# A change to a kernel

A Trainium2 kernel in raw Bass. Each change is traced through the code before it is run; then its result is given, and at the end why.

## The inputs

From the reference program:

~~~python
kernel_name = 'mk_conv_attn_hybrid_d4_conv_nchw128_r4_ca248a'
~~~

The reference program's inputs, by name, type and shape:

~~~text
x: float32 [16, 32, 16, 16]
L0_conv_A: float32 [16, 16]
L0_conv_Bm: float32 [16, 64]
L0_conv_Cm: float32 [64, 16]
L0_conv_D: float32 [64]
L0_conv_W_in: float32 [64, 32]
L0_conv_b_in: float32 [64]
L0_conv_W_out: float32 [32, 64]
L0_conv_b_out: float32 [32]
L0_conv_gamma: float32 [32]
L0_conv_beta: float32 [32]
L1_conv_w1: float32 [16, 32]
L1_conv_b1: float32 [16]
L1_conv_a1: float32 []
L1_conv_w2: float32 [16, 32]
L1_conv_b2: float32 [16]
L1_conv_a2: float32 []
L1_conv_wa: float32 [32, 32]
L1_conv_ba: float32 [32]
L1_conv_aa: float32 []
L2_attn_wq: float32 [32, 32]
L2_attn_wk: float32 [32, 32]
L2_attn_wv: float32 [32, 32]
L2_attn_wo: float32 [32, 32]
L2_attn_lora_A_q: float32 [8, 32]
L2_attn_lora_B_q: float32 [32, 8]
L2_attn_lora_A_k: float32 [8, 32]
L2_attn_lora_B_k: float32 [32, 8]
L2_attn_lora_A_v: float32 [8, 32]
L2_attn_lora_B_v: float32 [32, 8]
L2_ffn_W: float32 [32, 32]
L2_ffn_V: float32 [32, 32]
L2_ffn_gamma: float32 [32]
L2_ffn_beta: float32 [32]
L3_attn_fwd_in_proj: float32 [32, 164]
L3_attn_fwd_conv_w: float32 [96, 4]
L3_attn_fwd_conv_b: float32 [96]
L3_attn_fwd_A_log: float32 [4]
L3_attn_fwd_dt_bias: float32 [4]
L3_attn_fwd_D: float32 [4]
L3_attn_fwd_norm_w: float32 [64]
L3_attn_fwd_out_proj: float32 [64, 32]
L3_attn_bwd_in_proj: float32 [32, 164]
L3_attn_bwd_conv_w: float32 [96, 4]
L3_attn_bwd_conv_b: float32 [96]
L3_attn_bwd_A_log: float32 [4]
L3_attn_bwd_dt_bias: float32 [4]
L3_attn_bwd_D: float32 [4]
L3_attn_bwd_norm_w: float32 [64]
L3_attn_bwd_out_proj: float32 [64, 32]
L3_ffn_ffn_w1: float32 [33, 19, 32, 128]
L3_ffn_ffn_b1: float32 [33, 19, 128]
L3_ffn_ffn_w2: float32 [33, 19, 128, 32]
L3_ffn_ffn_b2: float32 [33, 19, 32]
L3_ffn_wq: float32 [33, 19, 32, 32]
L3_ffn_wk: float32 [33, 19, 32, 32]
L3_ffn_wv: float32 [33, 19, 32, 32]
L3_ffn_wo: float32 [33, 19, 32, 32]
L3_ffn_attn_mask: bool [33, 19]
L3_ffn_ffn_mask: bool [33, 19]
~~~

## The kernel

This version passes the check below. Parts that the changes do not touch are left out, as marked.

~~~python
from contextlib import ExitStack
import numpy as np
import concourse.bass as bass
from concourse import mybir
ALU = mybir.AluOpType
ACT = mybir.ActivationFunctionType
F32 = mybir.dt.float32
BF16 = mybir.dt.bfloat16
U32 = mybir.dt.uint32
I32 = mybir.dt.int32
AX = mybir.AxisListType.X
P = 128
B, C, T = 16, 32, 256
G = P // C
J = B // G
N = J * T
HALF = N // 2
TT = T // P
HEADS = 4
HD = C // HEADS
E2 = 2 * C
NS = 16
PH = E2 // HEADS
K = 4
NB, NOPS, HID = 33, 19, 128
ARENA = 29696
STATES = B * (T + 1)
BANKS = 8
STEP_BANK = HALF // B
assert BANKS * STEP_BANK == T
UNITS = 3 * B
STEPS = (4, 3, 3)
assert np.prod(STEPS) >= NB
EPS = 1e-5
MASKED = -1e30
ROWS = 2 * G * HEADS
WEIGHTS = [
    ("ident", P), ("centre", P), ("avg_by_group", G), ("block", P), ("eps", 1), ("one", 1),
    ("L0_W_in", P), ("L0_BmT", P), ("L0_AT", P), ("L0_Cm", P), ("L0_W_outT", P),
    ("L0_D", 1), ("L0_b_in", 1), ("L0_W_inT", E2), ("L0_beta", 1), ("L0_gamma", 1), ("L0_b_out", 1),
    ("L1_w1T", P), ("L1_w2T", P), ("L1_waT", P),
    ("L1_b1", 1), ("L1_b2", 1), ("L1_ba", 1), ("L1_a1", 1), ("L1_a2", 1), ("L1_aa", 1),
    ("neg_ident", P), ("ones32", C), ("group_mask", G),
    ("L2_wqT", P), ("L2_wkT", P), ("L2_wvT", P),
    ("L2_A_q", P), ("L2_A_k", P), ("L2_A_v", P), ("L2_B_qT", P), ("L2_B_kT", P), ("L2_B_vT", P),
    ("cos", T), ("sin", T), ("head_mask", G * HEADS), ("L2_wo_by_head", C),
    ("F_WT", P), ("F_VT", P), ("F_gamma", 1), ("F_beta", 1), ("avg_g", P),
    ("M_dtW", 2 * ROWS), ("M_dt_bias", 1), ("M_A_log", 1), ("M_sign", 1),
    ("key_rows", G), ("query_ones", G), ("query_rows", HEADS), ("key_minus_ones", HEADS), ("avg_e", 2 * C),
]
for _d in ("fwd", "bwd"):
    WEIGHTS += [(f"{_d}_proj", E2 + 2 * NS), (f"{_d}_taps", E2 + 2 * NS), (f"{_d}_z", 2 * P), (f"{_d}_bx", 1),
                (f"{_d}_bB", 1), (f"{_d}_bC", 1), (f"{_d}_D", 1), (f"{_d}_norm", 1), (f"{_d}_out", 2 * C)]
COL = {}
NW = 0
for _n, _w in WEIGHTS:
    COL[_n] = (NW, _w)
    NW += _w
CONSTS = [("identb", P), ("zeros", P), ("mask_above", P), ("mask_below", P), ("zeros2", P)]
CCOL = {}
NC = 0
for _n, _w in CONSTS:
    CCOL[_n] = (NC, _w)
    NC += _w
def hybrid_block(nc, x, weights, consts, w1, b1, w2, b2, wq, wk, wv, wo, attn_mask, ffn_mask, out):
    with ExitStack() as ctx:
        def sb(name, shape, dt=F32):
            return ctx.enter_context(nc.sbuf_tensor(name, shape, dt))
        class Signals(dict):
            def __missing__(self, what):
                self[what] = ctx.enter_context(nc.semaphore("s_" + what.replace(" ", "_")))
                return self[what]
        s = Signals()
        class Chain:
            def __init__(self, eng, sem):
                self.eng, self.sem, self.n = eng, sem, 0
            def __call__(self, ins):
                self.n += 1
                ins.then_inc(self.sem, 1)
                self.eng.wait_ge(self.sem, self.n)
        ps = ctx.enter_context(nc.psum_tensor("ps", [P, 8, HALF], F32))
        wsb = sb("wsb", [P, NW])
        csb = sb("csb", [P, NC], BF16)
        def W(name, rows=P):
            at, w = COL[name]
            return wsb[0:rows, at:at + w]
        def CB(name, rows=P):
            at, w = CCOL[name]
            return csb[0:rows, at:at + w]
        def CB_pair(first, second):
            assert CCOL[first][0] + CCOL[first][1] == CCOL[second][0]
            return csb[:, CCOL[first][0]:CCOL[second][0] + CCOL[second][1]]
        def banks(a, b):
            return ps[:, a:b, :].rearrange("p a b -> p (a b)")
        X = sb("X", [P, N])
        xc = sb("xc", [P, N])
        sq = sb("sq", [P, N])
        sigma = sb("sigma", [P, J * TT * G])
        xn = sb("xn", [P, N])
        u_w = sb("u_w", [P, P])
        g1 = sb("g1", [P, P])
        g2 = sb("g2", [P, P])
        d_wout = sb("d_wout", [E2, P])
        z_b = sb("z_b", [E2, 1])
        u_b = sb("u_b", [P, 1])
        o_b = sb("o_b", [P, 1])
        bn6 = sb("bn6", [P, J, 6])
        mv = sb("mv", [P, J, 2])
        rstd = sb("rstd", [P, J])
        prob = sb("prob", [P, 2, 3 * HALF])
        prob6 = prob[:].rearrange("p a (b c) -> p (a b) c", c=HALF)
        oat = sb("oat", [P, N])
        lora = sb("lora", [P, 3, P])
        den = sb("den", [P, N])
        vt = sb("vt", [P, J * TT, P])
        arena = sb("arena", [P, ARENA])
        states = arena[:, ARENA - STATES:].rearrange("p (g j t) -> p g j t", g=G, j=J)
        class Arena:
            def __init__(self):
                self.at = 0
            def __call__(self, *dims):
                n = int(np.prod(dims))
                v = arena[:, self.at:self.at + n]
                self.at += n
                assert self.at <= ARENA - STATES
                names = " ".join("abcd"[:len(dims)])
                if len(dims) == 1:
                    return v
                return v.rearrange(f"p ({names}) -> p {names}", **dict(zip("abcd", dims)))
        at = Arena()
        pr = at(3, N)
        pm = at(3, N)
        e2z = at(G, J, T)
        by_query1 = at(3, HALF)
        softmax1 = at(3, 4, TT)
        at = Arena()
        wqkv = sb("wqkv", [P, 3, P])
        wrot = sb("wrot", [P, 2, P])
        qk = at(2, N)
        qrs = at(N)
        kz = at(G * HEADS, J, T)
        by_query = at(3, HALF)
        softmax = at(3, 4, HEADS)
        nm = sb("nm", [P, 2, P], BF16)
        fst = sb("fst", [P, 8])
        at = Arena()
        xs = at(J, G, T + K - 1)
        wx = at(2, E2)
        wbc = at(2, 2, C)
        wout = at(2, 2 * C)
        xf = at(J, 2 * T)
        xdt = at(J * TT, G, HEADS, 2 * PH)
        bp = at(N)
        cp = at(N)
        bz = at(G, J, T)
        drow = bz.rearrange("p a b c -> p a (b c)")
        dtt = at(J * TT, 2 * ROWS)
        zf = at(J, 2 * T)
        yg = at(J, 2 * T)
        decay = at(3, HALF)
        gram = at(3, HALF)
        cs = at(J, T + 1)
        c3 = sb("c3", [P, J, T + 1], BF16)
        by_token = sb("by_token", [P, HEADS * N], BF16)
        low = lambda t: t.bitcast(BF16).rearrange("p (a n) -> p a n", n=N)
        key_side = ((low(xc[:]), low(sq[:])), (low(den[:]), low(vt[:].rearrange("p a b -> p (a b)"))))
        prob_flat = prob[:].rearrange("p a b -> p (a b)")
        query_side = (by_token[:].rearrange("p (h n) -> p h n", h=HEADS), low(prob_flat[:, 0:2 * N]))
        projected = prob_flat[:, 2 * N:3 * N]
        xr = x.rearrange("(j g) c h w -> (g c) j (h w)", g=G)
        Xj = X[:].rearrange("p (j t) -> p j t", j=J)
        def halves(t):
            return [t[:, h * HALF:(h + 1) * HALF] for h in range(2)]
        def norm_tensor(pe, n):
            for h in range(2):
                pe.wait_ge(s["X ready"], n + 1)
                nc.tensor.matmul(ps[:, h, :], W("centre"), halves(X)[h], start=True, stop=True).then_inc(s["centred"], 1)
            for h in range(2):
                pe.wait_ge(s["squares"], 2 * n + h + 1)
                for jt in range(h * 4, h * 4 + 4):
                    mm = nc.tensor.matmul(ps[:, 6 + h, jt * G:(jt + 1) * G], sq[:, jt * P:(jt + 1) * P], W("avg_by_group"),
                                          start=True, stop=True)
                mm.then_inc(s["variance"], 1)
            for h in range(2):
                pe.wait_ge(s["1/sigma"], 2 * n + h + 1)
                for jt in range(h * 4, h * 4 + 4):
                    mm = nc.tensor.matmul(ps[:, 2 + h, (jt % 4) * P:(jt % 4 + 1) * P],
                                          sq[:, jt * P:(jt + 1) * P], W("ident"),
                                          start=True, stop=True)
                mm.then_inc(s["1/sigma rows"], 1)
        def norm_vector(dve, n):
            for h in range(2):
                dve.wait_ge(s["squares"], 2 * n + h + 1)
                nc.vector.tensor_copy(halves(xc)[h], ps[:, h, :]).then_inc(s["centred copy"], 1)
            for h in range(2):
                dve.wait_ge(s["sigma"], 2 * n + h + 1)
                cols = sigma[:, h * 4 * G:(h + 1) * 4 * G]
                nc.vector.reciprocal(cols, cols).then_inc(s["1/sigma by token"], 1)
                dve.wait_ge(s["1/sigma by token"], 2 * n + h + 1)
                nc.vector.tensor_copy(halves(sq)[h].rearrange("p (a c) -> p a c", c=C),
                                      cols.unsqueeze(2).to_broadcast([P, 4 * G, C])).then_inc(s["1/sigma"], 1)
            for h in range(2):
                dve.wait_ge(s["1/sigma rows"], 2 * n + h + 1)
                dve.wait_ge(s["centred copy"], 2 * n + h + 1)
                nc.vector.tensor_tensor(halves(xn)[h], halves(xc)[h], ps[:, 2 + h, :], ALU.mult).then_inc(s["normalised"], 1)
        def norm_scalar(act, n):
            act.preload_act_table(ACT.Sqrt)
            for h in range(2):
                act.wait_ge(s["centred"], 2 * n + h + 1)
                nc.scalar.activation(halves(sq)[h], ps[:, h, :], ACT.Square).then_inc(s["squares"], 1)
            for h in range(2):
                act.wait_ge(s["variance"], 2 * n + h + 1)
                cols = slice(h * 4 * G, (h + 1) * 4 * G)
                nc.scalar.activation(sigma[:, cols], ps[:, 6 + h, cols], ACT.Sqrt, bias=W("eps")).then_inc(s["sigma"], 1)
        xnj = xn[:].rearrange("p (j t) -> p j t", j=J)
        def bank_fill(n, k, g, rows, w_in):
            mm = nc.tensor.matmul(ps[0:rows, k, g * P:(g + 1) * P], w_in[:, C * g:C * g + rows],
                                  xnj[:, :, STEP_BANK * k:STEP_BANK * (k + 1)], start=(g == 0), stop=True, skip_group_check=True)
            if g == G - 1:
                mm.then_inc(s["bank filled"], 1)
        def bank_out(k, g, rows, w_out):
            mm = nc.tensor.matmul(ps[C * g:C * g + C, k, 0:P], w_out, states[0:rows, g, :, STEP_BANK * k + 1:STEP_BANK * (k + 1) + 1],
                                  start=True, stop=True)
            if g == G - 1:
                mm.then_inc(s["bank out"], 1)
        def step_columns(k, rows, t):
            return ps[0:rows, k, :].rearrange("p (b t) -> p b t", t=STEP_BANK)[:, :, t]
        def recur_tensor(pe, n, rows, w_in, w_state, w_out):
            for t in range(T):
                k, r = t // STEP_BANK, t % STEP_BANK
                if r == 0 and n == 0:
                    pe.wait_ge(s["bank biased"], k + 1)
                if t > 0:
                    pe.wait_ge(s["state"], n * T + t)
                nc.tensor.matmul(step_columns(k, rows, r), w_state, states[0:rows, :, :, t].rearrange("p g j -> p (g j)"),
                                 start=False, stop=True, skip_group_check=True).then_inc(s["pre-state"], 1)
                if k > 0 and r in (4, 7, 10, 13):
                    bank_out(k - 1, (r - 4) // 3, rows, w_out)
                if k < BANKS - 1 and r in (17, 20, 23, 26):
                    if n == 0 and k + 1 == 6 and r == 17:
                        pe.wait_ge(s["L0 skip added"], 2)
                    if n == 1 and STEP_BANK * (k + 1) == P and r == 17:
                        pe.wait_ge(s["F input"], 2)
                    bank_fill(n, k + 1, (r - 17) // 3, rows, w_in)
            pe.wait_ge(s["state"], (n + 1) * T)
            for g in range(G):
                bank_out(BANKS - 1, g, rows, w_out)
        def recur_scalar(act, n, rows, func):
            for t in range(T):
                act.wait_ge(s["pre-state"], n * T + t + 1)
                nc.scalar.activation(states[0:rows, :, :, t + 1].rearrange("p g j -> p (g j)"),
                                     step_columns(t // STEP_BANK, rows, t % STEP_BANK), func).then_inc(s["state"], 1)
        def add_bank_out(dve, n, k):
            dve.wait_ge(s["bank out"], BANKS * n + k + 1)
            cols = Xj[:, :, STEP_BANK * k:STEP_BANK * (k + 1)]
            return nc.vector.tensor_tensor(cols, cols, ps[:, k, 0:P].rearrange("p (j t) -> p j t", j=J), ALU.add)
        def gate(dve, link, d, j):
            dve.wait_ge(s["M products"], 3 * B * d + 12 * (j + 1))
            link(nc.vector.scalar_tensor_tensor(yg[:, j, :], xf[:, j, :], W(("fwd", "bwd")[d] + "_D"), ps[:, 6 + j % 2, :],
                                                ALU.mult, ALU.add))
            dve.wait_ge(s["M z"], 4 * (d + 1))
            nc.vector.tensor_tensor(yg[:, j, :], yg[:, j, :], zf[:, j, :], ALU.mult).then_inc(s["M y"], 1)
        def decay_part(link, d, part):
            rows, dst = cs[ROWS * d:ROWS * (d + 1), :, :], c3[ROWS * part:ROWS * (part + 1), :, :]
            link(nc.vector.tensor_copy(dst, rows))
            if part < 2:
                link(nc.vector.tensor_tensor(rows, rows, dst, ALU.subtract))
        def decay_operand(d, k):
            sums = c3[:, :, 1 - d:1 - d + T]
            if k < G:
                return nc.vector.tensor_scalar(key_side[d][k // 2][:, k % 2, :].rearrange("p (j t) -> p j t", j=J), sums,
                                               W("key_rows")[:, k:k + 1], W("query_ones")[:, k:k + 1], ALU.mult, ALU.add)
            h = k - G
            return nc.vector.tensor_scalar(query_side[d][:, h, :].rearrange("p (j t) -> p j t", j=J), sums,
                                           W("query_rows")[:, h:h + 1], W("key_minus_ones")[:, h:h + 1], ALU.mult, ALU.add)
        at = Arena()
        w1z = at(G, HID)
        w1s = at(HID)
        w4 = at(4, C)
        wbd = at(4, P)
        hidden = at(2 * G, HALF)
        rq = at(2, N)
        rkz = at(G, J, T)
        rmb = at(J * TT * G)
        w2s = at(C)
        b1s = at(1)
        b2s = at(1)
        h0 = sb("h0", [C, C])
        best = sb("best", [1, 8])
        op_at = sb("op_at", [1, 8], U32)
        masks = sb("masks", [1, 2, NB * NOPS], I32)
        flags = prob[0:1].rearrange("p a b -> p (a b)")[:, 0:(NB + 1) * NOPS].rearrange("p (n o) -> p n o", n=NB + 1)
        skipped = sb("skipped", [1, NOPS])
        acting = sb("acting", [1, (NB + 1) * NOPS], I32)
        rnm = nm[0:J * TT * G]
        def routed(name, eng, attention, feed_forward, pick=None):
            count = [eng.alloc_register(f"n_{what}") for what in ("pick", "attention", "ffn")]
            for r in count:
                eng.reg_mov(r, 0)
            op, at, use_a, use_f = (eng.alloc_register(r) for r in ("op", "block", "attention_mask", "ffn_mask"))
            eng.wait_ge(s["op picked"], 1)
            eng.reg_load(op, op_at[0:1, 0:1])
            eng.reg_load(at, acting[0:1, bass.ds(nc.s_assert_within(eng.snap(op), 0, NOPS - 1), 1)])
            def step():
                i = nc.s_assert_within(eng.snap(at), 0, NB - 1)
                o = nc.s_assert_within(eng.snap(op), 0, NOPS - 1)
                at_op = nc.s_assert_within(i * NOPS + o, 0, NB * NOPS - 1)
                eng.reg_load(use_a, masks[0:1, 0, bass.ds(at_op, 1)])
                eng.reg_load(use_f, masks[0:1, 1, bass.ds(at_op, 1)])
                with eng.If_ne(use_a, 0):
                    attention(i, o, eng.snap(count[1]))
                    eng.reg_add(count[1], count[1], 1)
                eng.reg_add(count[0], count[0], 1)
                with eng.If_ne(use_f, 0):
                    feed_forward(i, o, eng.snap(count[2]), eng.snap(count[0]))
                    eng.reg_add(count[2], count[2], 1)
                if pick is not None:
                    with eng.If_eq(use_f, 0):
                        pick(eng.snap(count[0]))
                eng.wait_ge(s["op picked"], eng.snap(count[0]) + 1)
                eng.sem_inc(s[name + " saw the pick"], 1)
                eng.reg_load(op, op_at[0:1, 0:1])
                after = nc.s_assert_within(eng.snap(at) * NOPS + NOPS + eng.snap(op), 0, (NB + 1) * NOPS - 1)
                eng.reg_load(at, acting[0:1, bass.ds(after, 1)])
            outer, middle, inner = STEPS
            with eng.Fori(0, outer), eng.If_lt(at, NB), eng.Fori(0, middle), eng.If_lt(at, NB), eng.Fori(0, inner), eng.If_lt(at, NB):
                step()
        M_BLOCKS = (((0, 0), (0, 1), (1, 1)), ((0, 0), (1, 0), (1, 1)))
        block = ctx.enter_context(nc.Block())
        @block.sync
        def _(sp):
            sp.dma_start(Xj, xr).then_inc(s["x loaded"], 16)
            l0 = COL["L1_w1T"][0]
            sp.dma_start(wsb[:, 0:l0], weights[:, 0:l0]).then_inc(s["L0 weights loaded"], 16)
            sp.dma_start(wsb[:, l0:], weights[:, l0:]).then_inc(s["weights loaded"], 16)
            sp.dma_start(csb[:], consts).then_inc(s["consts loaded"], 16)
            sp.dma_start(masks[:, 0, :], attn_mask.rearrange("(a n) o -> a (n o)", a=1)).then_inc(s["masks loaded"], 16)
            sp.dma_start(masks[:, 1, :], ffn_mask.rearrange("(a n) o -> a (n o)", a=1)).then_inc(s["masks loaded"], 16)
            sp.wait_ge(s["M weights"], 1)
            sp.wait_ge(s["normalised"], 8)
            for i in range(K):
                for g in range(G):
                    sp.dma_start(xs[C * i:C * i + C, :, g, K - 1 - i:K - 1 - i + T],
                                 xn[C * g:C * g + C, :].rearrange("p (j t) -> p j t", j=J)).then_inc(s["M stack"], 16)
            sp.wait_ge(s["normalised"], 10)
            def attention(i, op, n):
                for m, w in enumerate((wq, wk, wv, wo)):
                    sp.dma_start(w4[:, m, :], w[bass.ds(i, 1), bass.ds(op, 1), :, :].rearrange("a b c d -> (a b) c d")
                                 .to_broadcast([G, C, C])).then_inc(s["R attention weights"], 16)
            def feed_forward(i, op, n, step):
                at = (bass.ds(i, 1), bass.ds(op, 1))
                sp.dma_start(w1s, w1[at[0], at[1], :, :].rearrange("a b c d -> (a b) c d").to_broadcast([G, C, HID]))\
                    .then_inc(s["R first weights"], 16)
                sp.wait_ge(s["R ffn written"], n * 2)
                sp.dma_start(b1s, b1[at[0], at[1], :].rearrange("a b (c d) -> (a b c) d", d=1)).then_inc(s["R ffn weights"], 16)
                sp.dma_start(w2s, w2[at[0], at[1], :, :].rearrange("a b c d -> (a b c) d")).then_inc(s["R ffn weights"], 16)
                sp.dma_start(b2s, b2[at[0], at[1], :].rearrange("a b (c d) -> (a b) c d", d=1).to_broadcast([G, C, 1]))\
                    .then_inc(s["R ffn weights"], 16)
            routed("sync", sp, attention, feed_forward)
            sp.wait_ge(s["X ready"], 6)
            sp.dma_start(out.rearrange("(j g) c h w -> (g c) j (h w)", g=G), Xj).then_inc(s["stored"], 16)
            sp.wait_ge(s["stored"], 16)
        @block.tensor
        def _(pe):
            pe.wait_ge(s["L0 weights loaded"], 16)
            nc.tensor.matmul(ps[:, 4, 0:P], W("L0_W_in", E2), W("L0_BmT", E2), start=True, stop=True)
            nc.tensor.matmul(ps[:, 4, P:2 * P], W("L0_Cm", E2), W("L0_W_outT", E2), start=True, stop=True)
            nc.tensor.matmul(ps[0:E2, 5, 0:1], W("L0_W_inT", C), W("L0_beta", C), start=True, stop=True).then_inc(s["L0 folds"], 1)
            pe.wait_ge(s["L0 z bias"], 1)
            nc.tensor.matmul(ps[:, 4, 2 * P:3 * P], W("L0_W_in", E2), d_wout[:], start=True, stop=True)
            nc.tensor.matmul(ps[:, 5, 2:3], W("L0_BmT", E2), z_b[:], start=True, stop=True)
            nc.tensor.matmul(ps[:, 5, 1:2], d_wout[:], z_b[:], start=True, stop=True).then_inc(s["L0 folds"], 1)
            norm_tensor(pe, 0)
            pe.wait_ge(s["L0 weights"], 1)
            pe.wait_ge(s["normalised"], 2)
            for g in range(G):
                bank_fill(0, 0, g, NS, u_w[:])
            for h in range(2):
                nc.tensor.matmul(ps[:, 6 + h, :], g2[:], halves(xn)[h], start=True, stop=True).then_inc(s["L0 skip"], 1)
            recur_tensor(pe, 0, NS, u_w[:], W("L0_AT", NS)[:, 0:NS], g1[0:NS, 0:C])
            pe.wait_ge(s["weights loaded"], 16)
            for i, w in enumerate("qkv"):
                mm = nc.tensor.matmul(ps[:, 0, i * P:(i + 1) * P], W("L2_A_" + w, HD), W(f"L2_B_{w}T", HD), start=True, stop=True)
            mm.then_inc(s["lora products"], 1)
            pe.wait_ge(s["gn done"], 1)
            for i, w in enumerate(("L1_w2T", "L1_w1T", "L1_waT")):
                for h in range(2):
                    nc.tensor.matmul(ps[:, 2 * i + h, :], W(w), halves(xn)[h], start=True, stop=True).then_inc(s["L1 proj"], 1)
            queries = pm[:, 1, :].rearrange("p (j t) -> p j t", j=J)
            pe.wait_ge(s["L1 prelu"], 2)
            for b in range(B + 4):
                if b < B:
                    j, g = b // G, b % G
                    if b < G:
                        pe.wait_ge(s["L1 keys"], b + 1)
                    if b >= 3:
                        pe.wait_ge(s["L1 exp"], b - 2)
                    for qt in range(TT):
                        mm = nc.tensor.matmul(ps[:, b % 3, qt * T:(qt + 1) * T], queries[:, j, qt * P:(qt + 1) * P], e2z[:, g, j, :],
                                              start=True, stop=True)
                    mm.then_inc(s["L1 scores"], 1)
                if b == 1:
                    pe.wait_ge(s["L1 prelu"], 3)
                    for jt in range(J * TT):
                        mm = nc.tensor.matmul(ps[:, 6 + jt // 4, (jt % 4) * P:(jt % 4 + 1) * P], pm[:, 2, jt * P:(jt + 1) * P],
                                              W("ident"), is_transpose=True, start=True, stop=True)
                    mm.then_inc(s["values turned"], 1)
                if 2 <= b < B + 2:
                    v = b - 2
                    pe.wait_ge(s["L1 probabilities"], v + 1)
                    if v >= 3:
                        pe.wait_ge(s["L1 turned saved"], v - 2)
                    for i in range(4):
                        mm = nc.tensor.matmul(ps[:, 3 + v % 3, i * P:(i + 1) * P], by_query1[:, v % 3, i * P:(i + 1) * P],
                                              W("ident"), is_transpose=True, start=True, stop=True)
                    mm.then_inc(s["L1 turned"], 1)
                if b >= 7 and b % G == 3:
                    j = (b - 7) // G
                    pe.wait_ge(s["L1 turned saved"], G * (j + 1))
                    pe.wait_ge(s["values by token"], 1)
                    for qt in range(TT):
                        c0 = (j % 2) * T + qt * P
                        for kt in range(TT):
                            for g in range(G):
                                mm = nc.tensor.matmul(ps[C * g:C * g + C, 6 + j // 2, c0:c0 + P], vt[:, j * TT + kt, C * g:C * g + C],
                                                      prob6[:, (j * G + g) % 6, (qt * TT + kt) * P:(qt * TT + kt + 1) * P],
                                                      start=(kt == 0), stop=(kt == TT - 1))
                    mm.then_inc(s["L1 pv"], 1)
            norm_tensor(pe, 1)
            pe.wait_ge(s["L2 weights"], 1)
            pe.wait_ge(s["normalised"], 4)
            for i, w in enumerate((wqkv[:, 1, :], wrot[:, 1, :], wqkv[:, 0, :], wrot[:, 0, :])):
                for h in range(2):
                    mm = nc.tensor.matmul(ps[:, 2 * i + h, :], w, halves(xn)[h], start=True, stop=True)
                mm.then_inc(s["L2 proj"], 1)
            pe.wait_ge(s["L2 rotated"], 1)
            for jt in range(J * TT):
                mm = nc.tensor.matmul(ps[:, jt // 4, (jt % 4) * P:(jt % 4 + 1) * P], xn[:, jt * P:(jt + 1) * P], wqkv[:, 2, :],
                                      start=True, stop=True)
            mm.then_inc(s["L2 proj"], 1)
            pe.wait_ge(s["consts loaded"], 16)
            pe.wait_ge(s["L2 values by token"], 1)
            pe.wait_ge(s["L2 rotated"], 2)
            q = qk[:, 0, :].rearrange("p (j t) -> p j t", j=J)
            for u in range(UNITS + 5):
                if u < UNITS:
                    b, part = u // 3, u % 3
                    j, g = b // G, b % G
                    if b < G and part == 0:
                        pe.wait_ge(s["L2 keys"] if g % 2 else s["L2 keys scalar"], g // 2 + 1)
                    if u >= 3:
                        pe.wait_ge(s["L2 exp"], u - 2)
                    bank = ps[:, part, :]
                    if part == 0:
                        nc.tensor.matmul(bank, CB("identb"), CB("mask_above").unsqueeze(1).to_broadcast([P, HEADS, P]),
                                         start=True, stop=False)
                        for h in range(HEADS):
                            mm = nc.tensor.matmul(bank[:, h * P:(h + 1) * P], q[:, j, 0:P], kz[:, g * HEADS + h, j, 0:P],
                                                  start=False, stop=(h == HEADS - 1))
                    else:
                        for h in range(2):
                            nc.tensor.matmul(bank[:, h * T:(h + 1) * T], q[:, j, P:T],
                                                  kz[:, g * HEADS + 2 * (part - 1) + h, j, :], start=(h == 0), stop=False)
                        mm = nc.tensor.matmul(bank.rearrange("p (h k) -> p h k", h=2)[:, :, P:T], CB("identb"),
                                              CB("mask_above").unsqueeze(1).to_broadcast([P, 2, P]), start=False, stop=True)
                    mm.then_inc(s["L2 scores"], 1)
                if u >= 2 and u - 2 < UNITS:
                    v = u - 2
                    pe.wait_ge(s["L2 probabilities"], v + 1)
# ... lines 470 to 474 left out
                    mm.then_inc(s["L2 turned"], 1)
                if u >= 5 and (u - 5) % 3 == 0 and (u - 5) // 3 < B:
                    b = (u - 5) // 3
                    j, g = b // G, b % G
                    pe.wait_ge(s["L2 turned saved"], 3 * (b + 1))
                    if b >= 2:
                        pe.wait_ge(s["L2 added"], b - 1)
                    for qt, kt in ((0, 0), (1, 0), (1, 1)):
                        for h in range(HEADS):
# ... lines 484 to 487 left out
                    mm.then_inc(s["L2 pv"], 1)
                if u >= 7 and (u - 7) % 3 == 0:
                    b = (u - 7) // 3
                    pe.wait_ge(s["L2 attended"], b + 1)
# ... lines 492 to 498 left out
            nc.tensor.matmul(ps[:, 6, 0:2], W("avg_g"), fst[:, 0:2], start=True, stop=True).then_inc(s["F stats"], 1)
            pe.wait_ge(s["F input"], 1)
            for g in range(G):
                bank_fill(1, 0, g, C, W("ident"))
# ... lines 503 to 508 left out
            def project_x(d):
                off = (K - 1) * d
                for gp in range(2):
                    for h in range(2):
                        for gl in range(2):
                            mm = nc.tensor.matmul(ps[E2 * gl:E2 * (gl + 1), 2 * gp + h, :], wx[:, d, :],
                                                  xs[:, 2 * h:2 * h + 2, 2 * gp + gl, off:off + T], start=True, stop=True)
                        mm.then_inc(s["M x proj"], 1)
            def project_z(d):
                for gp in range(2):
                    for h in range(2):
                        nc.tensor.matmul(ps[:, 2 * gp + h, :], W(("fwd", "bwd")[d] + "_z")[:, gp * P:(gp + 1) * P], halves(xn)[h],
                                         start=True, stop=True).then_inc(s["M z proj"], 1)
            def project_out(d):
                pe.wait_ge(s["M squares"], J * (d + 1))
                for bank, lhs, rhs, done in ((4, W("avg_e"), zf, s["M mean squares"]), (6, wout[:, d, :], yg, s["M out"])):
                    for h in range(2):
                        for gp in range(2):
                            mm = nc.tensor.matmul(ps[2 * C * gp:2 * C * (gp + 1), bank + h, :], lhs,
                                                  rhs[:, 2 * h:2 * h + 2, gp * T:(gp + 1) * T], start=True, stop=True)
                        mm.then_inc(done, 1)
# ... lines 530 to 539 left out
            for d in range(2):
# ... lines 541 to 572 left out
                for n in range(3 * B + 2):
                    if n < 3 * B:
# ... lines 575 to 579 left out
                        if n % 3 == 0:
# ... lines 581 to 584 left out
                            for i, (sk, tq) in enumerate(blocks):
                                mm = nc.tensor.matmul(ps[:, 4 + b % 2, i * P:(i + 1) * P], bz[:, g, j, sk * P:(sk + 1) * P],
                                                      cpj[:, j, tq * P:(tq + 1) * P], start=(i == 0), stop=(i == 2))
                            mm.then_inc(s["M CB"], 1)
                        diag = st_ == tt_
                        if diag:
                            nc.tensor.matmul(ps[:, n % 4, :], CB("identb"),
                                             CB("mask_below" if d == 0 else "mask_above").unsqueeze(1).to_broadcast([P, HEADS, P]),
                                             start=True, stop=False)
                        keys, queries = j * T + st_ * P, j * T + tt_ * P
                        nc.tensor.matmul(ps[:, n % 4, :], key_side[d][g // 2][:, g % 2, keys:keys + P],
                                         query_side[d][:, :, queries:queries + P], start=not diag, stop=True)\
                            .then_inc(s["M exponent"], 1)
                    if n >= 2:
# ... lines 599 to 602 left out
                        last = m % 3 == (d if tt_ == 0 else 2)
                        if m % 12 == 0 and 4 * d + j >= 2:
                            pe.wait_ge(s["M y"], 4 * d + j - 1)
                        pe.wait_ge(s["M gram"], 3 * B * d + m + 1)
                        c0 = (g // 2) * T + tt_ * P
                        y = [ps[E2 * (g % 2) + C * pair:E2 * (g % 2) + C * (pair + 1), 6 + j % 2, c0:c0 + P] for pair in range(2)]
                        for i in range(2):
                            for pair in range(2):
                                h = 2 * pair + i
                                mm = nc.tensor.matmul(y[pair], xdt[:, j * TT + st_, g, h, :], gram[:, m % 3, h * P:(h + 1) * P],
                                                      start=(first and i == 0), stop=(last and i == 1))
                        mm.then_inc(s["M products"], 1)
            project_out(1)
            norm_tensor(pe, 4)
            def attention(i, op, n):
# ... lines 618 to 642 left out
                for b in range(B + 1):
                    if b < B:
# ... lines 645 to 647 left out
                        for kt in range(TT):
                            nc.tensor.matmul(ps[:, b % 4, kt * T:(kt + 1) * T], rkz[:, g, j, kt * P:(kt + 1) * P], q[:, j, :],
                                             start=(kt == 0), stop=False)
                            for qt in range(TT):
                                row = (j * TT + qt) * G + g
                                for part in range(2):
                                    c0 = kt * T + qt * P
                                    mm = nc.tensor.matmul(ps[:, b % 4, c0:c0 + P],
                                                          CB("identb", rows)[:, row:row + 1].to_broadcast([rows, P]),
                                                          rnm[:, part, :], start=False, stop=(kt == 1 and qt == 1 and part == 1))
                        mm.then_inc(s["R scores T"], 1)
                    if b >= 1:
# ... lines 660 to 693 left out
        def _(act):
# ... lines 695 to 724 left out
            def keys_scalar(g):
                for h in range(HEADS):
                    gh = g * HEADS + h
                    ins = nc.scalar.activation(kz[:, gh, :, :].rearrange("p j t -> p (j t)"), qk[:, 1, :], ACT.Copy,
                                               scale=W("head_mask")[:, gh:gh + 1])
                ins.then_inc(s["L2 keys scalar"], 1)
# ... lines 731 to 767 left out
            def gates(d):
                for k in range(4):
                    gp, h = k // 2, k % 2
                    act.wait_ge(s["M z proj"], 4 * d + k + 1)
                    nc.scalar.activation(zf[:, 2 * h:2 * h + 2, gp * T:(gp + 1) * T],
                                         ps[:, k, :].rearrange("p (j t) -> p j t", j=2), ACT.Silu).then_inc(s["M z"], 1)
            def sigmas(d):
                for h in range(2):
                    act.wait_ge(s["M mean squares"], 2 * d + h + 1)
                    nc.scalar.activation(halves(oat)[h], halves(oat)[h] if d == 0 else ps[:, 4 + h, :], ACT.Sqrt, bias=W("eps"))\
                        .then_inc(s["M sigma"], 1)
            def squares(d, j):
                act.wait_ge(s["M y"], J * d + j + 1)
                nc.scalar.activation(zf[:, j, :], yg[:, j, :], ACT.Square).then_inc(s["M squares"], 1)
            gates(0)
            for d in range(2):
# ... lines 784 to 806 left out
                for n in range(3 * B):
# ... lines 808 to 811 left out
                    nc.scalar.activation(decay[:, n % 3, :], ps[:, n % 4, :], ACT.Exp).then_inc(s["M decay"], 1)
                    if n % 12 == 6 and n > 12:
                        squares(d, n // 12 - 1)
                    if d == 1 and n == 2:
                        act.wait_ge(s["M mean squares saved"], 2)
                        sigmas(0)
                        act.preload_act_table(ACT.Exp)
                squares(d, J - 1)
                act.preload_act_table(ACT.Silu if d == 0 else ACT.Sqrt)
            act.wait_ge(s["M forward added"], 1)
            sigmas(1)
            norm_scalar(act, 4)
            def attention(i, op, n):
                for m, dst in enumerate((rq[:, 0, :], rq[:, 1, :], oat[:])):
                    act.wait_ge(s["R proj"], n * 3 + (m + 1))
                    nc.scalar.activation(dst, banks(2 * m, 2 * m + 2), ACT.Copy).then_inc(s["R copied"], 1)
                act.wait_ge(s["R values turned"], n + 1)
                nc.scalar.activation(vt[:].rearrange("p a b -> p (a b)"), banks(6, 8), ACT.Copy).then_inc(s["R values by token"], 1)
                for b in range(B):
                    act.wait_ge(s["R scores T"], n * B + (b + 1))
                    if b >= 2:
                        act.wait_ge(s["R pv"], n * B + (b - 1))
                    nc.scalar.activation(prob[:, b % 2, 0:HALF], ps[:, b % 4, :], ACT.Exp, scale=C ** -0.5).then_inc(s["R exp"], 1)
            def feed_forward(i, op, n, step):
                act.preload_act_table(ACT.Relu)
                act.wait_ge(s["R ffn weights"], n * 48 + 48)
                for k in range(0, 2 * G, 2):
                    act.wait_ge(s["R hidden"], n * 8 + (k + 1))
                    nc.scalar.activation(hidden[:, k, :], ps[:, k % 4, :], ACT.Relu, bias=b1s).then_inc(s["R relu scalar"], 1)
            routed("scalar", act, attention, feed_forward)
        @block.vector
        def _(dve):
            link = Chain(dve, s["vector step"])
            dve.wait_ge(s["x loaded"], 16)
            nc.vector.memset(states[:, :, :, 0:1], 0.0).then_inc(s["X ready"], 1)
            dve.wait_ge(s["L0 weights loaded"], 16)
            nc.vector.tensor_scalar(d_wout[:], W("L0_W_outT", E2), W("L0_D", E2), None, ALU.mult).then_inc(s["L0 d_wout"], 1)
            dve.wait_ge(s["L0 folds"], 1)
            nc.vector.tensor_tensor(z_b[:], W("L0_b_in", E2), ps[0:E2, 5, 0:1], ALU.add).then_inc(s["L0 d_wout"], 1)
            dve.wait_ge(s["L0 d_wout"], 2)
            nc.vector.scalar_tensor_tensor(u_w[:], ps[:, 4, 0:P], W("L0_gamma"), W("block"), ALU.mult, ALU.mult)
            nc.vector.tensor_tensor(g1[:], W("block"), ps[:, 4, P:2 * P], ALU.mult).then_inc(s["L0 z bias"], 1)
            dve.wait_ge(s["L0 folds"], 2)
            nc.vector.scalar_tensor_tensor(g2[:], ps[:, 4, 2 * P:3 * P], W("L0_gamma"), W("block"), ALU.mult, ALU.mult)
            nc.vector.tensor_copy(u_b[:], ps[:, 5, 2:3])
            nc.vector.tensor_tensor(o_b[:], W("L0_b_out"), ps[:, 5, 1:2], ALU.add).then_inc(s["L0 weights"], 1)
            norm_vector(dve, 0)
            def bias_bank(k):
                dve.wait_ge(s["bank filled"], k + 1)
                nc.vector.tensor_scalar(ps[0:NS, k, :], ps[0:NS, k, :], u_b[0:NS], None, ALU.add).then_inc(s["bank biased"], 1)
            bias_bank(0)
            for h in range(2):
                dve.wait_ge(s["L0 skip"], h + 1)
                nc.vector.scalar_tensor_tensor(halves(X)[h], ps[:, 6 + h, :], o_b[:], halves(X)[h], ALU.add, ALU.add)\
                    .then_inc(s["L0 skip added"], 1)
            dve.wait_ge(s["L0 skip added"], 2)
            bias_bank(1)
            dve.wait_ge(s["masks loaded"], 32)
            either = flags.rearrange("p n o -> p (n o)")[:, 0:NB * NOPS]
            link(nc.vector.tensor_tensor(acting[:, 0:NB * NOPS], masks[:, 0, :], masks[:, 1, :], ALU.max))
# ... lines 872 to 876 left out
            link(nc.vector.tensor_copy(acting[:], flags.rearrange("p n o -> p (n o)")))
            for k in range(BANKS):
                if k > 0:
                    add_bank_out(dve, 0, k - 1)
                if 0 < k < BANKS - 1:
                    bias_bank(k + 1)
            link(add_bank_out(dve, 0, BANKS - 1))
            for j in range(J):
                ins = nc.vector.bn_stats(bn6[:, j, :], Xj[:, j, :])
# ... lines 886 to 907 left out
            def prelu(i, slope):
                dve.wait_ge(s["L1 biased"], i + 1)
                link(nc.vector.tensor_scalar(pm[:, i, :], pr[:, i, :], 0.0, W(slope), ALU.min, ALU.mult))
                nc.vector.scalar_tensor_tensor(pm[:, i, :], pr[:, i, :], 0.0, pm[:, i, :], ALU.max, ALU.add)\
                    .then_inc(s["L1 prelu"], 1)
# ... lines 913 to 949 left out
            def keys_vector(g):
                for h in range(HEADS):
                    gh = g * HEADS + h
                    ins = nc.vector.tensor_scalar(kz[:, gh, :, :].rearrange("p j t -> p (j t)"), qk[:, 1, :],
                                                  W("head_mask")[:, gh:gh + 1], None, ALU.mult)
                ins.then_inc(s["L2 keys"], 1)
            for u in range(UNITS + 6):
# ... lines 957 to 960 left out
                if u < UNITS:
# ... lines 962 to 966 left out
                    nc.vector.tensor_scalar(softmax[:, u % 3, 1, 0:heads], softmax[:, u % 3, 0, 0:heads], -HD ** -0.5, None, ALU.mult)\
                        .then_inc(s["L2 minus max"], 1)
                if u >= 1 and u - 1 < UNITS:
                    v = u - 1
                    heads = HEADS if v % 3 == 0 else 2
# ... lines 972 to 974 left out
                    nc.vector.tensor_tensor(rows, rows, softmax[:, v % 3, 3, 0:heads].unsqueeze(2)
                                            .to_broadcast([P, heads, HALF // heads]), ALU.mult).then_inc(s["L2 probabilities"], 1)
                if u >= 6 and (u - 6) % 3 == 0 and (u - 6) // 3 < B:
                    b = (u - 6) // 3
                    dve.wait_ge(s["L2 pv"], b + 1)
                    if b >= G:
                        dve.wait_ge(s["L2 out"], b - G + 1)
                    nc.vector.tensor_copy(oat[:, (b % G) * T:(b % G + 1) * T], ps[:, 6 + b % 2, 0:T]).then_inc(s["L2 attended"], 1)
                if u >= 8 and (u - 8) % 3 == 0:
                    b = (u - 8) // 3
                    dve.wait_ge(s["L2 out"], b + 1)
                    rows = X[C * (b % G):C * (b % G) + C, (b // G) * T:(b // G + 1) * T]
                    ins = nc.vector.tensor_tensor(rows, rows, ps[C * (b % G):C * (b % G) + C, 6 + b % 2, T:2 * T], ALU.add)
                    ins.then_inc(s["L2 added"] if b < B - 1 else s["X ready"], 1)
            norm_vector(dve, 2)
            for h in range(2):
# ... lines 991 to 1005 left out
            for tc in range(TT):
                cols = slice(tc * P, (tc + 1) * P)
                nc.vector.tensor_scalar(xn[:].rearrange("p (j t) -> p j t", j=J)[:, :, cols],
                                        banks(4, 6).rearrange("p (j t) -> p j t", j=J)[:, :, cols], fst[:, 5:6], fst[:, 6:7],
                                        ALU.mult, ALU.add).then_inc(s["F input"], 1)
            nc.vector.memset(wbc.rearrange("p a b c -> p (a b c)"), 0.0)
            nc.vector.memset(xs[:, :, :, 0:K - 1], 0.0)
# ... lines 1013 to 1020 left out
            ins.then_inc(s["M weights"], 1)
            for k in range(BANKS):
                ins = add_bank_out(dve, 1, k)
            ins.then_inc(s["X ready"], 1)
# ... lines 1025 to 1049 left out
            for d, name in enumerate(("fwd", "bwd")):
# ... lines 1051 to 1054 left out
                def times_dt(q):
                    dve.wait_ge(s["M x turned"], 4 * d + q + 1)
                    for i in range(2):
                        ins = nc.vector.tensor_tensor(
                            xdt[:, 2 * q:2 * q + 2].rearrange("p a g (q i) e -> p a (g q) (i e)", i=2)
                            [:, :, :, i * (C + PH):i * (C + PH) + PH],
                            ps[:, q, :].rearrange("p (a r e) -> p a r e", a=2, e=2 * PH)[:, :, :, i * PH:(i + 1) * PH],
                            dtt[:, 2 * q:2 * q + 2, :].rearrange("p a (r i) -> p a r i", i=2)
                            [:, :, d * ROWS // 2:d * ROWS // 2 + 2 * G, i:i + 1].to_broadcast([P, 2, 2 * G, PH]), ALU.mult)
                    return ins
                def split_b(g):
                    nc.vector.tensor_scalar(bz[:, g, :, :].rearrange("p j t -> p (j t)"), bp, W("group_mask")[:, g:g + 1],
                                            None, ALU.mult).then_inc(s["M B split"], 1)
# ... lines 1068 to 1073 left out
                for n in range(3 * B):
                    b, count = n // 3, 3 * B * d + n
                    dve.wait_ge(s["M CB"], B * d + b + 1)
                    dve.wait_ge(s["M decay"], count + 1)
                    if count >= 3:
# ... lines 1079 to 1085 left out
                    if n == 3:
                        split_b(3)
                    if n % 12 == 3 and n > 12:
                        gate(dve, link, d, n // 12 - 1)
                    if d == 0 and n in (6, 9, 12):
                        decay_part(link, 1, n // 3 - 2)
                    if d == 0 and 20 <= n < 20 + G + HEADS:
                        ins = decay_operand(1, n - 20)
                        if n == 20 + G + HEADS - 1:
                            ins.then_inc(s["M decay operands"], 1)
                    if d == 1 and n % 12 == 8:
                        dve.wait_ge(s["M sigma"], 2)
                        cols = slice((n // 12) * T, (n // 12 + 1) * T)
# ... lines 1099 to 1101 left out
                        if n == 44:
                            ins.then_inc(s["M forward added"], 1)
                gate(dve, link, d, J - 1)
            for h in range(2):
# ... lines 1106 to 1114 left out
            def pick(n):
                nc.vector.transpose(h0[:], xn[0:C, 0:C]).then_inc(picks, 1)
                dve.wait_ge(picks, n * 3 + 1)
                dve.sem_inc(s["vector pick step"], 1)
                nc.vector.max(best[:], h0[0:1, 0:NOPS]).then_inc(picks, 1)
                dve.wait_ge(picks, n * 3 + 2)
                dve.sem_inc(s["vector pick step"], 1)
                nc.vector.max_index(op_at[:], best[:], h0[0:1, 0:NOPS]).then_inc(picks, 1)
                dve.wait_ge(picks, n * 3 + 3)
                nc.vector.memset(h0[0:1, 0:1], 0.0).then_inc(s["op picked"], 1)
# ... lines 1125 to 1162 left out
                def out_half(h):
                    dve.wait_ge(s["R ffn out"], n * 8 + 4 * (h + 1))
                    nc.vector.tensor_scalar(halves(xn)[h], ps[:, 4 + h, :], b2s, None, ALU.add).then_inc(s["R ffn written"], 1)
# ... lines 1166 to 1178 left out
def _grouped(w):
    out = np.zeros((P, P), np.float32)
    for g in range(G):
        out[C * g:C * g + w.shape[0], C * g:C * g + w.shape[1]] = w
    return out
def _slots(v):
    out = np.zeros(v.shape[:-1] + (G, C), np.float32)
    out[..., :, :v.shape[-1]] = v[..., None, :]
    return out.reshape(v.shape[:-1] + (P,))
def _pack(a):
    w = np.zeros((P, NW), np.float32)
    def put(name, v):
        at, width = COL[name]
        v = np.asarray(v, np.float32)
        if v.ndim == 1:
            v = v[:, None]
        assert v.shape[1] == width, (name, v.shape)
        w[:v.shape[0], at:at + width] = v
# ... lines 1197 to 1202 left out
    put("avg_g", np.tile(np.eye(C), (G, G)) / G)
# ... lines 1204 to 1212 left out
    put("L0_W_in", np.tile(a["L0_conv_W_in"], (1, G)))
# ... lines 1214 to 1216 left out
    put("L0_W_outT", np.tile(a["L0_conv_W_out"].T, (1, G)))
# ... lines 1218 to 1221 left out
    put("L0_gamma", np.tile(a["L0_conv_gamma"], G))
    put("L0_b_out", np.tile(a["L0_conv_b_out"], G))
# ... lines 1224 to 1232 left out
    for n in "qkv":
        put(f"L2_A_{n}", np.tile(a["L2_attn_lora_A_" + n], (1, G)))
        put(f"L2_B_{n}T", np.tile(a["L2_attn_lora_B_" + n].T, (1, G)))
    freq = (1.0 / np.float32(10000.0) ** (np.arange(0, HD, 2, dtype=np.float32) / HD)).astype(np.float32)
    angle = np.arange(T, dtype=np.float32)[:, None] * freq[None, :]
    put("cos", np.tile(np.repeat(np.cos(angle), 2, axis=1).T, (P // HD, 1)))
    put("sin", np.tile(np.repeat(np.sin(angle), 2, axis=1).T, (P // HD, 1)))
    put("F_WT", _grouped(a["L2_ffn_W"].T))
    put("F_VT", _grouped(a["L2_ffn_V"].T))
    put("F_gamma", np.tile(a["L2_ffn_gamma"], G))
    put("F_beta", np.tile(a["L2_ffn_beta"], G))
    dtw, dtb, alog = (np.zeros(n + (2, 2, G, HEADS), np.float32) for n in ((P,), (), ()))
    for d, name in enumerate(("fwd", "bwd")):
        m = {k: a[f"L3_attn_{name}_{k}"] for k in ("in_proj", "conv_w", "conv_b", "A_log", "dt_bias", "D", "norm_w", "out_proj")}
        taps = m["conv_w"].T if d == 0 else m["conv_w"].T[::-1]
        put(name + "_proj", np.tile(m["in_proj"][:, E2:2 * E2 + 2 * NS], (K, 1)))
# ... lines 1249 to 1253 left out
        put(name + "_bx", np.tile(m["conv_b"][:E2], 2))
        put(name + "_bB", _slots(m["conv_b"][E2:E2 + NS]))
        put(name + "_bC", _slots(m["conv_b"][E2 + NS:]))
        put(name + "_D", np.tile(np.repeat(m["D"], PH), 2))
        put(name + "_norm", np.tile(m["norm_w"], 2))
# ... lines 1259 to 1268 left out
    use, group, head = (v.reshape(-1) for v in np.meshgrid(range(2), range(G), range(HEADS), indexing="ij"))
    of_group, of_head = group[:, None] == np.arange(G), head[:, None] == np.arange(HEADS)
    for name, v in (("key_rows", of_group * use[:, None]), ("query_ones", of_group * (1 - use[:, None])),
                    ("query_rows", of_head * (1 - use[:, None])), ("key_minus_ones", -1 * of_head * use[:, None])):
        put(name, np.tile(v, (3, 1)))
    put("avg_e", np.repeat(np.repeat(np.eye(2), E2, axis=0), C, axis=1) / E2)
    return w
def _pack_consts(dtype):
    c = np.zeros((P, NC), np.float32)
    def put(name, v):
        at, width = CCOL[name]
        c[:v.shape[0], at:at + width] = v
    r = np.arange(P)
    put("identb", np.eye(P))
    put("mask_above", np.where(r[None, :] > r[:, None], MASKED, 0))
    put("mask_below", np.where(r[None, :] < r[:, None], MASKED, 0))
    return c.astype(dtype)
def _words(mask):
    padded = np.zeros(mask.shape + (4,), np.uint8)
    padded[..., 0] = mask.view(np.uint8)
    return padded.view(np.int32)[..., 0]
def kernel(**inputs):
# ... lines 1291 to 1294 left out
    arrays = {
        "x": np.ascontiguousarray(a["x"]),
        "weights": _pack(a),
        "consts": _pack_consts(mybir.dt.np(BF16)),
        "w1": a["L3_ffn_ffn_w1"], "b1": a["L3_ffn_ffn_b1"], "w2": a["L3_ffn_ffn_w2"], "b2": a["L3_ffn_ffn_b2"],
        "wq": a["L3_ffn_wq"], "wk": a["L3_ffn_wk"], "wv": a["L3_ffn_wv"], "wo": a["L3_ffn_wo"],
# ... lines 1301 to 1303 left out
    args = {k: nc.dram_tensor(k, v.shape, mybir.dt.from_np(v.dtype), kind="ExternalInput").ap() for k, v in arrays.items()}
    args["out"] = nc.dram_tensor("out", (B, C, 16, 16), F32, kind="ExternalOutput").ap()
# ... lines 1306 to 1308 left out
~~~

## The check

Each version is built for the chip and then run in the instruction-level simulator with its race detector on. The run must end, and the outputs must be finite and agree with the reference within bounds. A version can fail by a data race, a semaphore race, a deadlock, NaN or inf, wrong values, a read of memory that it has not written, or a refusal by the build. The simulator fills memory that was never written with NaN and refuses most reads of bytes that still belong to an earlier tile.

## Change 1, to the kernel above

~~~diff
--- before.py
+++ after.py
@@ -31,6 +31,8 @@
 UNITS = 3 * B
 STEPS = (4, 3, 3)
 assert np.prod(STEPS) >= NB
+SPARE_ROWS, SPARE_COLS = 32, 256
+SPARE_NOT_AT = (4, 7, 10, 13, 17, 20, 23, 26)
 EPS = 1e-5
 MASKED = -1e30
 ROWS = 2 * G * HEADS
@@ -225,22 +227,29 @@
                 mm.then_inc(s["bank out"], 1)
         def step_columns(k, rows, t):
             return ps[0:rows, k, :].rearrange("p (b t) -> p b t", t=STEP_BANK)[:, :, t]
+        def spare_matmul(k):
+            nc.tensor.matmul(ps[0:SPARE_ROWS, (k + 2) % BANKS, 0:SPARE_COLS], CB("identb")[:, 0:SPARE_ROWS],
+                             CB_pair("mask_above", "mask_below")[:, 0:SPARE_COLS], start=True, stop=True)
         def recur_tensor(pe, n, rows, w_in, w_state, w_out):
             for t in range(T):
                 k, r = t // STEP_BANK, t % STEP_BANK
+                if n == 0 and t == 0:
+                    pe.wait_ge(s["consts loaded"], 16)
+                if n == 0 and k == 4 and r == 0:
+                    pe.wait_ge(s["L0 skip added"], 2)
+                if n == 1 and k == 2 and r == 0:
+                    pe.wait_ge(s["F input"], 2)
                 if r == 0 and n == 0:
                     pe.wait_ge(s["bank biased"], k + 1)
                 if t > 0:
                     pe.wait_ge(s["state"], n * T + t)
                 nc.tensor.matmul(step_columns(k, rows, r), w_state, states[0:rows, :, :, t].rearrange("p g j -> p (g j)"),
                                  start=False, stop=True, skip_group_check=True).then_inc(s["pre-state"], 1)
+                if t % STEP_BANK not in SPARE_NOT_AT:
+                    spare_matmul(k)
                 if k > 0 and r in (4, 7, 10, 13):
                     bank_out(k - 1, (r - 4) // 3, rows, w_out)
                 if k < BANKS - 1 and r in (17, 20, 23, 26):
-                    if n == 0 and k + 1 == 6 and r == 17:
-                        pe.wait_ge(s["L0 skip added"], 2)
-                    if n == 1 and STEP_BANK * (k + 1) == P and r == 17:
-                        pe.wait_ge(s["F input"], 2)
                     bank_fill(n, k + 1, (r - 17) // 3, rows, w_in)
             pe.wait_ge(s["state"], (n + 1) * T)
             for g in range(G):
~~~

### Trace

1. The diff, in order.
   - Constants: `SPARE_ROWS, SPARE_COLS = 32, 256` and `SPARE_NOT_AT`, eight values of `r`.
   - `spare_matmul(k)`: a TensorE write to `ps[0:32, (k+2)%8, 0:256]`, reading `csb` (`identb`, `mask_above`, `mask_below`), with `start=True` and no increment.
   - `recur_tensor`: a wait on "consts loaded" at n=0, t=0. The "L0 skip added" wait moves to n=0, k=4, r=0, and the "F input" wait to n=1, k=2, r=0.
   - A call of `spare_matmul(k)` after the step matmul on 24 of each 32 steps. The two old waits before `bank_fill` go.

2. Operand legality. `CB("identb")[:, 0:32]` is [128, 32] bf16 and `CB_pair("mask_above", "mask_below")[:, 0:256]` is [128, 256] bf16. The two masks are adjacent in `CONSTS`, so the assertion in `CB_pair` holds. The output is 32 partitions by 256 fp32, or 1024 bytes, inside one 2 KiB bank. The values are 0 and about -1e30, finite in bf16 and fp32. The source is written by `sp.dma_start(csb[:], consts).then_inc(s["consts loaded"], 16)`, and the wait for 16 stands before the first spare. A single DMA uses that semaphore, so the full count means the data has landed.

3. Do the new waits deadlock? The consts DMA on sync waits for nothing. "L0 skip added" reaches 2 after DVE's two additions, which need only "L0 skip", issued before `recur_tensor(pe, 0, ...)`. "F input" reaches 2 after two DVE writes whose inputs are in banks 4 and 5. The first already gates `bank_fill(1, 0, ...)`, and the second follows it in the same printed loop without another wait. No cycle.

4. Does a spare spoil a bank's accumulation state? In block k, live banks are k (recurrence), k-1 (`bank_out`) and k+1 (`bank_fill`). The spare goes to k+2. At k=0 it writes bank 2. In block 1, r=17, `bank_fill(n, 2, 0, ...)` has `start=(g == 0)`, so it clears the bits of bank 2 over the written quadrant and overwrites its first 128 columns. Fills g=1..3 find clear bits and overwrite columns 128..511. By then the spare targets bank 3. The -1e30 values are therefore replaced before the recurrence adds there. The Trainium skill's PSUM page gives exactly this bank × quadrant clearing, and matmuls on TensorE complete in program order. At k=6 and k=7 the targets are banks 0 and 1, neither filled again in that recurrence. The TensorE-only side closes.

5. n=0, banks 2 to 7.
   - Banks 2 and 3 held the 1/sigma rows. DVE reads them before "normalised" reaches 2, for which PE waits.
   - Banks 4 and 5 held folds. DVE reads them up to the increment of "L0 weights", for which PE waits.
   - Banks 6 and 7 hold the skip. DVE reads both for "L0 skip added". The first spares there are in blocks 4 and 5, and the moved wait for 2 stands at the head of block 4.

6. n=0, wrap to bank 0. DVE reads bank 0 in `add_bank_out(dve, 0, 0)`, which takes `ps[:, 0, 0:P]`. In block 6 PE has first met `pe.wait_ge(s["bank biased"], 7)`. The seventh increment is `bias_bank(6)`, made in DVE's iteration k=5, after `add_bank_out` for banks 0 to 4. DVE is a strict FIFO, so its PSUM read of bank 0 precedes that increment. Block 7 needs count 8, from iteration k=6, after the add of bank 5, so bank 1 is covered. ACT's reads of the step columns are covered by "state". The wrap is safe here.

7. n=1, start. Block 0 writes bank 2 and block 1 bank 3. Their earlier uses are partly in omitted lines; the printed "F input" waits order all of DVE's compute up to those increments, and the omitted lines are not guessed at. Block 2 writes bank 4, which DVE reads through `banks(4, 6)` for "F input"; the wait for 2 is now at block 2, r=0. Bank 5 follows in block 3. The removed wait guarded the fill of bank 4 at block 3, and the new one is earlier, so `xn` is still ready. Closes.

8. n=1, wrap to bank 0. Which wait replaces "bank biased"? That wait is conditional: `if r == 0 and n == 0`. In n=1, PE waits only for "F input" (satisfied before the bank additions begin) and `pe.wait_ge(s["state"], n * T + t)`. "state" is incremented by ACT in `recur_scalar`, whose only wait is "pre-state", incremented by PE. DVE is not in that loop.

9. The DVE side in n=1 is `for k in range(BANKS): ins = add_bank_out(dve, 1, k)`, and only after all eight comes `ins.then_inc(s["X ready"], 1)`. For k=0 it waits "bank out" for 9, raised by PE in block 1 at r=13. It then reads `ps[:, 0, 0:P]`, all partitions, columns 0..127 of bank 0. The spare at n=1, t=192 (k=6, r=0) writes `ps[0:32, 0, 0:256]`. The overlap is partitions 0..31, columns 0..127.

10. Does any path order that read before the write? PE at t=192 holds "state" 448. That implies ACT's steps are done, but none of them depends on an addition by DVE. "bank out" runs from PE to DVE only. "X ready" is raised after the eighth addition, and `recur_tensor` never waits for it. So nothing orders the pair. The same holds for bank 1 in block 7. Before the change PE never returned to bank 0 or 1 within the recurrence, since `bank_fill` stops at bank 7 and `bank_out(7)` writes bank 7. The gap of about five blocks makes a late read unlikely in time, but it is not a synchronisation. If DVE were late, it would add -1e30 products or collide in the bank; the skill's PSUM page requires a semaphore guard per bank × quadrant.

11. Weighing. Operands, accumulation bits, moved waits and the n=0 wrap hold. The n=1 wrap leaves a PE write and a DVE read of bank 0 unordered on every schedule, then bank 1. Values would probably come out right under normal timing, so the race detector is expected to object first: a data race in PSUM at the sixth-to-zero wrap of the second recurrence.

Verdict before the run: it fails with a data race (chance of passing: 14 in 100).

### Result

The version failed with a data race.

~~~text
PsumBankConflict: PSUM bank conflict (core 0): PE WRITE(ps) and the earlier DVE READ(ps) both use PSUM bank 0, partitions 0-31, and nothing orders them: the earlier instruction is DVE instruction #483 and engine PE is only synchronized with DVE instructions through #471.
Prior Instruction I-7700 : DVE TensorTensor wait:S[s_bank_out]>=9 out=[dt.float32@X_set:[[1024, 128], [256, 4], [1, 32]]] in=[dt.float32@X_set:[[1024, 128], [256, 4], [1, 32]], dt.float32@ps_set:[[4096, 128], [1, 128]]] op=AluOpType.add 
Current Instruction I-2724 :  PE Matmult out=[dt.float32@ps_set:[[4096, 32], [1, 256]]] in=[dt.bfloat16@csb_set+256:[[640, 128], [1, 256]], dt.bfloat16@csb_set:[[640, 128], [1, 32]]] start_tensor_calc=True stop_tensor_calc=True tile_size=(128, 32) tile_position=(0, 0) 
~~~

## Trying a fix

Steps 8 to 10 found this fault. PE I-2724 is the spare write to bank 0, partitions 0-31; DVE I-7700, #483, is `add_bank_out(dve, 1, 0)` waiting for `s_bank_out` 9. PE knows DVE only through #471. Bank 1 needs the same guard.

~~~diff
--- before.py
+++ after.py
@@ -240,4 +240,6 @@
                 if n == 1 and k == 2 and r == 0:
                     pe.wait_ge(s["F input"], 2)
+                if n == 1 and k >= BANKS - 2 and r == 0:
+                    pe.wait_ge(s["F bank added"], k + 3 - BANKS)
                 if r == 0 and n == 0:
                     pe.wait_ge(s["bank biased"], k + 1)
@@ -1031,4 +1033,6 @@
             for k in range(BANKS):
                 ins = add_bank_out(dve, 1, k)
+                if k < 2:
+                    ins.then_inc(s["F bank added"], 1)
             ins.then_inc(s["X ready"], 1)
             norm_vector(dve, 3)
~~~

At blocks 6 and 7 of the second recurrence PE waits for counts 1 and 2, raised when the additions from banks 0 and 1 complete. Those additions need "bank out" 9 and 10, raised in blocks 1 and 2, so no cycle appears. The last addition keeps its single "X ready" increment. One more semaphore is used. The remaining risk is a later use of banks 0 and 1 in left-out lines, which looks small because PE writes stay in queue order. Chance of passing: 91 in 100.

The patched version passed the check.

The pass confirms that the two counts order the bank 0 and bank 1 additions before the spares of blocks 6 and 7, and that no deadlock follows; the patched version was not run on a chip. It cures the fault and keeps all the spares at their places. It gives up PE's freedom to enter those two blocks ahead of DVE's additions, and takes one more semaphore. The printed code shows no other place to mend.

## Why change 1 failed

The deciding rule is in the message and the Trainium skill's PSUM page: accesses by two engines to one bank × quadrant must be ordered. Before the change, the pair needed no wait in that direction: PE's last writes to banks 0 and 1 in the second recurrence were the products that "bank out" announces to DVE. By that page an overlap on a chip is a real collision, and a late DVE would also read mask values. The lead of several blocks makes that unlikely in time (not run).

The trace in hindsight. Steps 8 to 10 decided it, and they hold apart from one phrase. Step 10 says "PE never returned to bank 0 or 1 within the recurrence"; `bank_out(0, ...)` writes bank 0 in block 1 and `bank_out(1, ...)` writes bank 1 in block 2, at r = 4, 7, 10, 13. The true fact is that PE did not write them after those products, the last at r=13, which DVE waits for.

The counts hold: "state" 448 at t=192, and "bank biased" 7 from `bias_bank(6)`. Step 7 left banks 2 and 3 in n=1 open on left-out lines. The patched version still writes them in blocks 0 and 1, and the check reported no conflict there.

To carry over. When added PE writes rotate through PSUM banks, check for each pass of a shared routine that a wait, or a chain of waits, orders the other engine's last access, read or write, to the wrapped bank and quadrant before the new write; a wait conditional on the first pass does not cover the other engine's accesses in a later pass.
